# A change to a kernel

A Trainium2 kernel in raw Bass. Each change is traced through the code before it is run; then its result is given, and at the end why.

## The inputs

From the reference program:

~~~python
kernel_name = 'mk_vit_tower_postln_d2_tok_img768_r4_195dc9'
~~~

The reference program's inputs, by name, type and shape:

~~~text
x: float32 [8, 3, 128, 128]
L0_tok_w_patch: float32 [768, 192]
L0_tok_b_patch: float32 [192]
L0_tok_g1: float32 [192]
L0_tok_beta1: float32 [192]
L0_tok_w_qkv: float32 [192, 2304]
L0_tok_w_out: float32 [768, 192]
L0_tok_b_out: float32 [192]
L0_tok_g2: float32 [192]
L0_tok_beta2: float32 [192]
L0_tok_w_ff1: float32 [192, 768]
L0_tok_b_ff1: float32 [768]
L0_tok_w_ff2: float32 [768, 192]
L0_tok_b_ff2: float32 [192]
L0_attn_wq: float32 [4, 192, 192]
L0_attn_wk: float32 [4, 192, 192]
L0_attn_wv: float32 [4, 192, 192]
L0_attn_wo: float32 [4, 192, 192]
L0_attn_w_gate: float32 [192, 768]
L0_attn_w_up: float32 [192, 768]
L0_ffn_v_w: float32 [192]
L0_ffn_v_b: float32 []
L0_ffn_gate_w: float32 [192, 8]
L0_ffn_gate_b: float32 [8]
L0_ffn_w1: float32 [8, 192, 768]
L0_ffn_b1: float32 [8, 768]
L0_ffn_w2: float32 [8, 768, 192]
L0_ffn_b2: float32 [8, 192]
L0_ffn_out_w: float32 [2, 192]
L0_ffn_out_b: float32 [192]
L0_ffn_bk_scale: float32 [192]
L1_attn_log_slope: float32 [12]
L1_attn_Wq: float32 [192, 192]
L1_attn_Wk: float32 [192, 192]
L1_attn_Wv: float32 [192, 192]
L1_attn_Wo: float32 [192, 192]
L1_attn_Wg1: float32 [192, 16]
L1_attn_Wg2: float32 [16, 192]
L1_attn_ln_w: float32 [192]
L1_attn_ln_b: float32 [192]
L1_ffn_moe0_W1: float32 [192, 768]
L1_ffn_moe0_b1: float32 [768]
L1_ffn_moe0_W2: float32 [768, 192]
L1_ffn_moe0_b2: float32 [192]
L1_ffn_A1_W: float32 [5, 192, 768]
L1_ffn_A1_b: float32 [5, 768]
L1_ffn_A2_W: float32 [5, 768, 192]
L1_ffn_A2_b: float32 [5, 192]
L1_ffn_G_W: float32 [6, 192, 2]
L1_ffn_mids: int32 [64]
~~~

## The kernel

This version passes the check below. Parts that the changes do not touch are left out, as marked.

~~~python
from contextlib import ExitStack
import numpy as np
import concourse.bass as bass
from concourse import mybir
F32 = mybir.dt.float32
I32 = mybir.dt.int32
ALU = mybir.AluOpType
ACT = mybir.ActivationFunctionType
AX = mybir.AxisListType
P = 128
B, C, IMG, PATCH = 8, 3, 128, 16
GRID = IMG // PATCH
S = GRID * GRID
T = B * S
NT = T // P
D = 192
DB = D - P
CH = ((0, P), (P, DB))
H = 12
PAIRS = H // 2
DH0 = 64
DH = D // H
MLP = 768
NF = MLP // P
EA = 4
EM = 8
NCLS = 6
NC = NCLS * B
EPS = 1e-5
NEG = -1e30
R_FF1, R_MOE, R_M0, R_A1, R_LNA, R_LNB = 0, NF, NF * 9, NF * 10, NF * 15, NF * 15 + 4
NROWS = R_LNB + 4
def vit_tower(nc, a, out):
    ctx = ExitStack()
    with ctx:
# ... lines 36 to 51 left out
        ps = ctx.enter_context(nc.psum_tensor("ps", [P, 8, 512], F32))
        ident = sb("ident", [P, P])
        tok = sb("tok", [P, NT, D])
        xn = sb("xn", [P, NT, D])
        xT = sb("xT", [P, 2, T])
# ... lines 57 to 59 left out
        mv = sb("mv", [P, NT, 2])
        rstd = sb("rstd", [P, NT])
        neghalf = sb("neghalf", [P, NT])
# ... lines 63 to 65 left out
        bc = {n: sb("bc_" + n, [P, D]) for n in
# ... lines 67 to 107 left out
        gsb = take(NT, D)
# ... lines 109 to 113 left out
        NSLOT = 3
        w1s = takew(NSLOT, 2, MLP)
        w2s = takew(NSLOT, NF, D)
        m0w2 = takew(NF, D)
# ... lines 118 to 122 left out
        m0w1 = take(2, MLP)
# ... lines 124 to 127 left out
        hT = take(2, NF, T)
# ... lines 129 to 156 left out
        comb = take(NT, EM)
# ... lines 158 to 161 left out
        clsx = take(D)
# ... lines 163 to 174 left out
        chA = take(S, rows=16)
        alt = take(S, rows=16)
        chr_ = take(4, rows=16)
        chB = take(S, 2, rows=16)
        chS = take(S, 2, rows=16)
        chE = take(S, 2, rows=8)
        chG = take(2, S, rows=8)
        chQ = take(2, S, rows=8)
        chF = take(2, S, rows=8)
        names = """x_in wpatch_in rows_in bcast_in wqkv_in wout_in ff_in raw_in rawg_in small_in
# ... lines 185 to 187 left out
            wt_mm wt_act wt_dve
            var_ready rstd_ready ln_done xT_mm xT_act xT_dve
# ... lines 190 to 196 stand in the diff
            gate1_mm gate1_done gate3_mm gate3_done q3_mm q3_done k3_done v3_mm v3_done km_done
            e3_mm e3_done pv3_mm og_done decay_exp decay_done dist_ready
            xg_done cl_mm cl_sub cl_exp mcls_done hc_mm hc_add hc_done hmix_done cls_mm clsx_mm cls_out_ready
            fin_ready dve_step pool_step zero_cls""".split()
        s = {n: sem(n) for n in names}
        slot_in = [sem(f"slot_in{i}") for i in range(NSLOT)]
        def col(i):
            return colc[:, i:i + 1]
        def two(bank):
            return ps[:, bank:bank + 2, 0:2 * D]
        def two_t(bank, i):
            return ps[:, bank + i // 2, (i % 2) * D:(i % 2) * D + D]
        def pairs_of(x):
            return x.rearrange("p (a b) d -> p a (b d)", a=2)
        tok2, xn2 = pairs_of(tok[:, :, :]), pairs_of(xn[:, :, :])
# ... lines 212 to 219 left out
        def _(sp):
            def load(dst, src, name):
                sp.dma_start(dst, src).then_inc(s[name], 16)
# ... lines 223 to 262 left out
            sp.wait_ge(s["y_mm"], 1)
# ... lines 264 to 272 left out
            for e in range(EM):
                k = e % NSLOT
                if e >= NSLOT:
                    sp.wait_ge(s["y_mm"], 1 + e - NSLOT + 1)
                for c, (r0, n) in enumerate(CH):
                    sp.dma_start(w1s[0:n, k, c], a["w1"][e, r0:r0 + n]).then_inc(slot_in[k], 16)
                sp.dma_start(w2s[:, k], a["w2"][e].rearrange("(f p) n -> p f n", p=P)).then_inc(slot_in[k], 16)
                if e == NSLOT - 1:
                    sp.wait_ge(s["gu_mm"], NT)
                    sp.wait_ge(s["silu_done"], NT)
                    sp.wait_ge(s["ln_done"], 3 * NT)
# ... lines 284 to 288 left out
            for b in range(B):
                sp.wait_ge(s["fin_ready"], b // 2 + 1)
                r = S * (b % 2)
                sp.dma_start(o3[b, NCLS:S, :], xn[r + NCLS:r + S, b // 2, :]).then_inc(s["out_done"], 16)
            sp.wait_ge(s["fin_ready"], NT + 1)
            for i in range(NCLS):
                sp.dma_start(o3[:, i, :], clsx[i * B:(i + 1) * B, :]).then_inc(s["out_done"], 16)
            sp.wait_ge(s["out_done"], 16 * (B + NCLS))
        @block.gpsimd
        def _(pool):
            steps = [0]
            def link(ins):
                steps[0] += 1
                ins.then_inc(s["pool_step"], 1)
                pool.wait_ge(s["pool_step"], steps[0])
            told = {}
            def tell(ins, name):
                told[name] = told.get(name, 0) + 1
                ins.then_inc(s[name], 1)
                pool.wait_ge(s[name], told[name])
# ... lines 309 to 315 left out
            for h in range(2):
                r = slice(64 * h, 64 * h + 64)
# ... lines 318 to 322 left out
            link(pool.affine_select(out=lower, in_=lower, compare_op=ALU.is_gt, fill=0.0, base=0,
                                    pattern=[[1, EM], [-1, EM]], channel_multiplier=0))
# ... lines 325 to 327 left out
            tell(pool.memset(mcls, 0.0), "consts_made")
            pool.wait_ge(s["patch_mm"], 2)
            for k in range(2):
                for h in range(2):
# ... lines 332 to 343 stand in the diff
                    pool.wait_ge(s["bcast_in"], 7 * 16)
# ... lines 345 to 351 stand in the diff
                for e in range(EA):
# ... lines 353 to 359 stand in the diff
            link(pool.memset(vbd, 0.0))
            for k in range(2):
                for im in range(2):
                    r = slice(64 * im, 64 * im + 64)
# ... lines 364 to 366 left out
            tell(ins, "zeros_made")
            pool.wait_ge(s["decay_exp"], 1)
            for h in range(2):
                r = slice(64 * h, 64 * h + 64)
                ins = pool.affine_select(out=decay[r], in_=decay[r], compare_op=ALU.is_ge, fill=0.0, base=0,
                                         pattern=[[0, PAIRS], [1, S]], channel_multiplier=-1)
# ... lines 373 to 379 stand in the diff
            pool.wait_ge(s["gu_mm"], NT)
            link(pool.memset(q3, 0.0))
            link(pool.memset(q3b, 0.0))
            tell(pool.memset(vbd3, 0.0), "zeros_made")
            pool.wait_ge(s["chain_in"], 2)
            pool.dma_start(chE, chS[8:16]).then_inc(s["chE_in"], 16)
# ... lines 386 to 402 stand in the diff
                act.wait_ge(s["xr_T"], 2 * j + 2)
                act.activation(patch_out(2 * j + 1), patch_in(2 * j + 1), ACT.Copy).then_inc(s["xpT_act"], 1)
            def turned_weights(e):
                act.wait_ge(s["wt_mm"], e + 1)
                act.activation(wT[:, 0, e, 0:2, :], ps[:, 0, 0:2 * D].rearrange("p (a b) -> p a b", a=2), ACT.Copy)
                act.activation(wT[:, 0, e, 2, :], ps[:, 1, 0:D], ACT.Copy)
                act.activation(wT[0:DB, 1, e, 2, :], ps[0:DB, 1, D:2 * D], ACT.Copy)
                act.activation(wguT[:, e, 0, :], ps[:, 4, 0:2 * D], ACT.Copy).then_inc(s["wt_act"], 1)
            act.wait_ge(s["colc_done"], 1)
            act.wait_ge(s["xT_mm"], 1)
            act.activation(xT[:, 0, :], ps[:, 6, :], ACT.Identity, bias=col(R_LNA + 1),
                           scale=col(R_LNA)).then_inc(s["xT_act"], 1)
# ... lines 415 to 417 left out
            def pT_out(hp):
# ... lines 419 to 421 left out
                act.activation(pT0[:, hp % 2].rearrange("p a b -> p (a b)"), ps[:, 5, :],
                               ACT.Copy).then_inc(s["pT0_done"], 1)
            act.wait_ge(s["zeros_made"], 1)
            def q0_out(hp):
# ... lines 426 to 428 left out
                for h in range(2):
                    r = slice(64 * h, 64 * h + 64)
                    ins = act.activation(qbd[r, hp % 2, :, h, :],
                                         ps[r, 0, :].rearrange("p (b i) -> p b i", b=B), ACT.Copy)
# ... lines 433 to 442 left out
            turned_weights(1)
            act.wait_ge(s["xT_mm"], 2)
# ... lines 445 to 452 stand in the diff
                    act.activation(dst[:, f, :], ps[:, bank, :], func, bias=col(bias0 + f)).then_inc(s["h_act"], 1)
            hidden(ffh, R_FF1, ACT.Gelu)
            turned_weights(2)
            turned_weights(3)
            act.wait_ge(s["xT_mm"], 3)
            act.activation(xT[:, 0, :], ps[:, 6, :], ACT.Copy).then_inc(s["xT_act"], 1)
            def k_out(e):
                for c, (r0, n) in enumerate(CH):
# ... lines 461 to 463 left out
                    for g in range(n // 32):
                        r = slice(32 * g, 32 * g + 32)
                        ins = act.activation((kbdB if c else kbd)[r, :, g, :],
                                             ps[r, 4 + 2 * c, :].rearrange("p (b j) -> p b j", b=B), ACT.Copy)
# ... lines 468 to 471 left out
            def pT1_out(n):
# ... lines 473 to 475 left out
                act.activation(pT1[:, n % 2].rearrange("p (a b) c -> p a (b c)", a=2), ps[:, 0:2, 0:3 * P],
                               ACT.Copy).then_inc(s["pT1_done"], 1)
# ... lines 478 to 480 left out
            for n in range(NT * EA + 2):
# ... lines 482 to 490 left out
                if t == 1 and e >= 1:
                    act.wait_ge(s["wo1_mm"], 2 * e - 1)
                    act.activation(fT[:, e - 1, 0, :], ps[:, 2, :], ACT.Copy).then_inc(s["fT_act"], 1)
# ... lines 494 to 497 left out
            for i in range(NT):
                act.wait_ge(s["gu_mm"], i + 1)
                act.activation(gsb[:, i, :], ps[:, i, 0:D], ACT.Silu).then_inc(s["silu_done"], 1)
            act.wait_ge(s["xT_mm"], 4)
            act.activation(xT[:, 0, :], ps[:, 6, :], ACT.Copy).then_inc(s["xT_act"], 1)
            act.wait_ge(s["lg_sub"], 1)
            act.activation(lg, lg, ACT.Exp).then_inc(s["lg_exp"], 1)
            for e in range(EM):
                if e >= 2:
                    act.wait_ge(s["y_mm"], 1 + e - 1)
                hidden(hT[:, e % 2], R_MOE + NF * e, ACT.Gelu_apprx_tanh)
            act.wait_ge(s["xT_mm"], 5)
            act.activation(xT[:, 0, :], ps[:, 6, :], ACT.Copy).then_inc(s["xT_act"], 1)
            act.wait_ge(s["gate1_mm"], 1)
            act.activation(g1T, ps[0:16, 7, :], ACT.Copy).then_inc(s["gate1_done"], 1)
            act.wait_ge(s["zeros_made"], 3)
            for c, (r0, n) in enumerate(CH):
                act.wait_ge(s["q3_mm"], 2 * c + 1)
                for g in range(n // 32):
                    r = slice(32 * g, 32 * g + 32)
# ... lines 518 to 522 left out
            for j in range(B // 2):
                act.wait_ge(s["v3_mm"], j + 1)
                bank = 4 + j % 2
                for h in range(2):
                    r = slice(64 * h, 64 * h + 64)
                    src = ps[r, bank, 0:2 * D].rearrange("p (m a h d) -> p m a h d", m=2, a=PAIRS, h=2)
                    for m in range(2):
                        ins = act.activation(vbd3[r, 2 * j + m, :, h, :], src[:, m, :, h, :], ACT.Silu)
                ins.then_inc(s["v3_done"], 1)
            act.wait_ge(s["gate3_mm"], 1)
            act.activation(pairs_of(gate3), two(6), ACT.Sigmoid).then_inc(s["gate3_done"], 1)
            act.wait_ge(s["xT_mm"], 6)
            act.activation(xT[:, 0, :], ps[:, 6, :], ACT.Copy).then_inc(s["xT_act"], 1)
            act.wait_ge(s["xT_mm"], 7)
# ... lines 537 to 546 stand in the diff
            def link(ins):
                steps[0] += 1
                ins.then_inc(s["dve_step"], 1)
                dve.wait_ge(s["dve_step"], steps[0])
# ... lines 551 to 561 left out
            link(dve.tensor_copy(parity[:, 1:2], par_i[:, :]))
# ... lines 563 to 580 stand in the diff
                return lambda i: x[:, i, :]
            dve.wait_ge(s["bcast_in"], 7 * 16)
            for j in range(2):
                dve.wait_ge(s["patch_mm"], j + 1)
# ... lines 585 to 595 stand in the diff
                dve.tensor_copy(woT[0:96, :, e, :], ps[0:96, 3, 0:2 * D].rearrange("p (a b) -> p a b", a=2))
                dve.tensor_copy(wguT[0:DB, e, 1, :], ps[0:DB, 5, 0:2 * D]).then_inc(s["wt_dve"], 1)
            dve.wait_ge(s["xT_mm"], 1)
            dve.tensor_scalar(xT[0:DB, 1, :], ps[0:DB, 7, :], col(R_LNB)[0:DB], col(R_LNB + 1)[0:DB],
                              ALU.mult, ALU.add).then_inc(s["xT_dve"], 1)
# ... lines 601 to 619 left out
            def softmax0_out(hp):
# ... lines 621 to 624 left out
                dve.tensor_tensor(p0[:, k], p0[:, k], mx0[:, 1, :].unsqueeze(2).to_broadcast([P, B, S]),
                                  ALU.mult).then_inc(s["p0_done"], 1)
# ... lines 627 to 633 left out
            for hp in range(PAIRS):
# ... lines 635 to 637 left out
                out0(hp)
# ... lines 639 to 666 stand in the diff
                    if c == 0 and e >= 1:
                        dve.wait_ge(s["s1_mm"], NT * e)
                    for h in range(2):
                        ins = dve.tensor_scalar(qm[0:n, c, :, h, :],
                                                ps[0:n, 3 + 2 * c, :].rearrange("p (b i) -> p b i", b=B),
                                                parity[0:n, h:h + 1], None, ALU.mult)
                    ins.then_inc(s["qk1_dve"], 1)
            def v_out(e):
                for j in range(2):
# ... lines 676 to 678 left out
                    for im in range(2):
                        r = slice(64 * im, 64 * im + 64)
# ... lines 681 to 725 left out
            for n in range(N1 + 3):
# ... lines 727 to 738 left out
                elif t == 2 and e >= 1:
                    dve.wait_ge(s["wo1_mm"], 2 * e)
                    dve.tensor_copy(fT[0:DB, e - 1, 1, :], ps[0:DB, 2, :]).then_inc(s["fT_dve"], 1)
# ... lines 742 to 753 stand in the diff
            dve.wait_ge(s["v_mm"], 1)
            link(dve.tensor_scalar(vrow, ps[0:1, 4, :], vb[0:1], 3.0, ALU.add, ALU.min))
            link(dve.tensor_scalar(vrow, vrow, -3.0, -2.0, ALU.max, ALU.add))
# ... lines 757 to 759 left out
            gb = gateb[:, :].unsqueeze(1).to_broadcast([P, NT, EM])
            link(dve.tensor_tensor(lg, ps[:, 5, 0:NT * EM].rearrange("p (a b) -> p a b", a=NT), gb, ALU.add))
            link(dve.tensor_reduce(lmx, lg, AX.X, ALU.max))
            dve.tensor_tensor(lg, lg, lmx.unsqueeze(2).to_broadcast([P, NT, EM]),
                              ALU.subtract).then_inc(s["lg_sub"], 1)
            dve.wait_ge(s["lg_exp"], 1)
            link(dve.tensor_reduce(lmx, lg, AX.X, ALU.add))
# ... lines 767 to 782 left out
            dve.tensor_tensor(comb, comb, lmx.unsqueeze(2).to_broadcast([P, NT, EM]),
                              ALU.mult).then_inc(s["comb_done"], 1)
# ... lines 785 to 790 left out
            def chain_step(n):
# ... lines 792 to 794 left out
                link(dve.scalar_tensor_tensor(chS[:, n, :], chS[:, n - 1, :], chr_[:, 3:4], chB[:, n, :],
                                              ALU.mult, ALU.add))
            def features():
                link(dve.tensor_tensor(chS[:, :, 0], chS[:, :, 0], alt, ALU.mult))
                dve.engine_nop().then_inc(s["chain_in"], 1)
                dve.wait_ge(s["chE_in"], 16)
                dve.tensor_tensor(chG[:, 0, :], chS[0:8, :, 0], chE[:, ::-1, 0], ALU.add)
                link(dve.tensor_tensor(chG[:, 1, :], chS[0:8, :, 1], chE[:, ::-1, 1], ALU.add))
                dve.tensor_tensor(chG[:, 0, :], chG[:, 0, :], chA[0:8], ALU.subtract)
                link(dve.tensor_scalar(chG[:, 1, :], chG[:, 1, :], 1.0, None, ALU.add))
                link(dve.tensor_tensor(chQ, chG, chG, ALU.mult))
                link(dve.tensor_tensor(chQ[:, 0, :], chQ[:, 0, :], chQ[:, 1, :], ALU.add))
                link(dve.reciprocal(chQ[:, 1, :], chQ[:, 0, :]))
                dve.tensor_tensor(chF[:, 0, :], chG[:, 0, :], chQ[:, 1, :], ALU.mult)
# ... lines 809 to 824 stand in the diff
                    dve.wait_ge(s["combT_mm"], 1)
                    dve.tensor_copy(combT[0:EM], ps[0:EM, 6, :]).then_inc(s["combT_done"], 1)
                for n in range(1 + PER * e, min(S, 1 + PER * (e + 1))):
# ... lines 828 to 834 stand in the diff
            dve.wait_ge(s["xT_dve"], 5)
            for c, (r0, n) in enumerate(CH):
                ins = dve.tensor_copy(xd[0:n, c], xT[0:n, c, :].rearrange("p (b i) -> p b i", b=B)
                                      .unsqueeze(2).to_broadcast([n, B, 2, S]))
            ins.then_inc(s["xd_done"], 1)
            for c, (r0, n) in enumerate(CH):
                dve.wait_ge(s["k3_done"], c + 1)
                for h in range(2):
                    ins = dve.tensor_scalar(km3[0:n, c, :, h, :], ksb[0:n, c, :].rearrange("p (b i) -> p b i", b=B),
                                            parity[0:n, h:h + 1], None, ALU.mult)
                ins.then_inc(s["km_done"], 1)
            dve.wait_ge(s["decay_done"], 1)
            for t in range(NT):
                dve.wait_ge(s["e3_mm"], t + 1)
                ins = dve.tensor_tensor(
                    E3[t // 2][:, t % 2].rearrange("p a m i -> p m a i"),
                    ps[:, 2 * (t % 2):2 * (t % 2) + 2, 0:PAIRS * S].rearrange("p m (a i) -> p m a i", a=PAIRS),
                    decay[:, :, :].unsqueeze(1).to_broadcast([P, 2, PAIRS, S]), ALU.mult)
                ins.then_inc(s["e3_done"], 1)
            dve.wait_ge(s["gate3_done"], 1)
            dve.wait_ge(s["pv3_mm"], 1)
# ... lines 856 to 879 stand in the diff
                ins = dve.tensor_copy(xcls[0:n, c, :].rearrange("p (i b) -> p i b", i=NCLS),
                                      xT[0:n, c, :].rearrange("p (b n) -> p n b", n=S)[:, 0:NCLS, :])
# ... lines 882 to 884 left out
            for c, (r0, n) in enumerate(CH):
                for q in range(2):
                    ins = dve.tensor_tensor(xg[0:n, c, q, :].rearrange("p (i b) -> p i b", i=NCLS),
                                            xcls[0:n, c, :].rearrange("p (i b) -> p i b", i=NCLS),
                                            gwc[0:n, c, :, q:q + 1].to_broadcast([n, NCLS, B]), ALU.mult)
            ins.then_inc(s["xg_done"], 1)
            dve.wait_ge(s["cl_mm"], 1)
            cl = ps[:, 4, 0:2 * NC].rearrange("p (q n) -> p q n", q=2)
# ... lines 893 to 907 left out
            for x in range(5):
                dve.wait_ge(s["hc_mm"], x + 1)
                src = ps[:, 6 + x % 2, 0:NF * NC].rearrange("p (f n) -> p f n", f=NF)
                bias = colc[:, R_A1 + NF * x:R_A1 + NF * (x + 1)].unsqueeze(2).to_broadcast([P, NF, NC])
                dve.tensor_tensor(hcls[:, x], src, bias, ALU.add).then_inc(s["hc_add"], 1)
            dve.wait_ge(s["bcast_in"], 7 * 16)
            link(dve.tensor_tensor(tok[:, :, :], xn[:, :, :],
                                   bc["m0_b2"][:, :].unsqueeze(1).to_broadcast([P, NT, D]), ALU.add))
# ... lines 916 to 919 left out
            for i in range(NCLS):
                n = slice(i * B, (i + 1) * B)
                for first, then, g in ((i // 2, 3 + i % 2, 0), (3 + i % 2, i // 2, 1)):
# ... lines 923 to 938 stand in the diff
                return pe.matmul(o, l, r, start=start, stop=stop)
            def tr(o, i):
                k = i.shape[0]
                return pe.transpose(o, i, ident[0:k, 0:k])
            pe.wait_ge(s["ident_made"], 1)
            for j in range(2 * C):
# ... lines 945 to 947 left out
                for w in range(4):
                    ins = tr(ps[:, j, w * P:(w + 1) * P], xq[:, c, 4 * half + w, :])
# ... lines 950 to 960 left out
            tr(ps[:, 7, 384:384 + NROWS], rowc[0:NROWS, :]).then_inc(s["colc_mm"], 1)
            def turn_weights(e):
# ... lines 963 to 968 left out
                for oc, (o0, on) in enumerate(CH):
                    for m in range(3):
                        for ic, (i0, n) in enumerate(CH):
                            bank, at = ((2 if ic else 0), m * D) if m < 2 else (1, ic * D)
                            tr(ps[0:n, bank, at + o0:at + o0 + on], raw[0:on, oc, e, m, i0:i0 + n])
                    for h in range(2):
                        tr(ps[0:96, 3, h * D + o0:h * D + o0 + on], rawo[0:on, oc, e, h, :])
                    for m in range(2):
                        for ic, (i0, n) in enumerate(CH):
                            ins = tr(ps[0:n, 4 + ic, m * D + o0:m * D + o0 + on],
                                     rawg[0:on, oc, m, e * D + i0:e * D + i0 + n])
                ins.then_inc(s["wt_mm"], 1)
            def turn_tokens(x, n, normed=None):
                for i in range(NT):
                    if normed:
                        pe.wait_ge(s["ln_done"], NT * (normed - 1) + i + 1)
                    for c, (r0, rn) in enumerate(CH):
                        ins = tr(ps[0:rn, 6 + c, i * P:(i + 1) * P], x[:, i, r0:r0 + rn])
                ins.then_inc(s["xT_mm"], 1)
            def xT_ready(n):
                pe.wait_ge(s["xT_act"], n)
                pe.wait_ge(s["xT_dve"], n)
            pe.wait_ge(s["colc_done"], 1)
            turn_tokens(xn, 1, 1)
            xT_ready(1)
            pe.wait_ge(s["wqkv_in"], 32)
            def project0(hp):
                for m in range(2):
                    if hp >= 1:
                        pe.wait_ge(s["q0_done" if m == 0 else "kv0_done"], hp if m == 0 else 2 * hp - 1)
                    for c, (r0, n) in enumerate(CH):
                        at = m * H * DH0 + hp * P
                        ins = mm(ps[:, m, :], wqkv[0:n, c, at:at + P], xT[0:n, c, :], c == 0, c == 1)
# ... lines 1002 to 1049 left out
            pe.wait_ge(s["oT0_done"], PAIRS)
            pe.wait_ge(s["wout_in"], 16)
# ... lines 1052 to 1059 stand in the diff
            xT_ready(2)
            pe.wait_ge(s["wt_act"], 2)
            pe.wait_ge(s["wt_dve"], 2)
            jobs = [0]
            def up(w, tiles=range(NF)):
                for f in tiles:
                    if jobs[0] >= 4:
                        pe.wait_ge(s["h_act"], jobs[0] - 3)
                    bank = jobs[0] % 4
                    jobs[0] += 1
# ... lines 1070 to 1091 stand in the diff
            pe.wait_ge(s["wt_dve"], 4)
            pe.nop().then_inc(s["y_mm"], 1)
            def project1(e):
                for c, (r0, n) in enumerate(CH):
                    if c == 1 and e >= 1:
                        pe.wait_ge(s["s1_read"], NT * e)
                    for m in range(2):
                        for k, (k0, kn) in enumerate(CH):
                            ins = mm(ps[0:n, 3 + 2 * c + m, :], wT[0:kn, k, e, m, r0:r0 + n], xT[0:kn, k, :],
# ... lines 1101 to 1110 left out
            def scores1(n):
# ... lines 1112 to 1118 left out
                for m in range(2):
                    b, bank = 2 * t + m, 3 + 2 * (n % 2) + m
# ... lines 1121 to 1153 left out
            def join(e, c):
# ... lines 1155 to 1158 left out
                r0, n = CH[c]
# ... lines 1160 to 1206 left out
            for e in range(EM + 1):
                if e < EM:
                    pe.wait_ge(slot_in[e % NSLOT], 48 * (e // NSLOT + 1))
# ... lines 1210 to 1215 left out
                if e == EM - 1:
                    pe.wait_ge(s["chF_in"], 32)
                    pe.wait_ge(s["y_done"], EM - 2)
                    for i in range(NT):
                        mm(two_t(6, i), combT[0:EM, i * P:(i + 1) * P], b2m[0:EM], True, False)
                        ins = mm(two_t(6, i), frow[:, i * P:(i + 1) * P], ow3[0:3], False, True)
                    ins.then_inc(s["extra_mm"], 1)
                if e >= 1:
                    d = e - 1
                    if d == EM - 1:
                        pe.wait_ge(s["extra_done"], 1)
                    if d == 1:
                        pe.wait_ge(s["combT_done"], 1)
# ... lines 1229 to 1235 stand in the diff
            for c, (r0, n) in enumerate(CH):
                ins = mm(ps[0:16, 7, :], wg1[0:n, c, :], xT[0:n, c, :], c == 0, c == 1)
            ins.then_inc(s["gate1_mm"], 1)
            for c, (r0, n) in enumerate(CH):
                for m in range(2):
                    for k, (k0, kn) in enumerate(CH):
                        ins = mm(ps[0:n, 2 * c + m, :], wq3[0:kn, m, k, r0:r0 + n], xT[0:kn, k, :], k == 0, k == 1)
# ... lines 1243 to 1268 left out
            for t in range(NT):
                if t >= 2:
                    pe.wait_ge(s["e3_done"], t - 1)
                for m in range(2):
                    b, bank = 2 * t + m, 2 * (t % 2) + m
                    mm(ps[:, bank, 0:4 * S], km3[:, 0, b].rearrange("p h i -> p (h i)"),
                       q3[:, b].rearrange("p a i -> p (a i)"), True, True)
                    ins = mm(ps[:, bank, 4 * S:6 * S], km3[0:DB, 1, b].rearrange("p h i -> p (h i)"),
                             q3b[0:DB, b].rearrange("p a i -> p (a i)"), True, True)
# ... lines 1278 to 1282 left out
            turn_tokens(gate3, 6)
            xT_ready(6)
# ... lines 1285 to 1291 stand in the diff
                return xcls[0:n, c, :]
            pe.wait_ge(s["xcls_done"], 1)
            pe.wait_ge(s["m0_in"], 48)
            up(m0w1, range(2))
            pe.wait_ge(s["xg_done"], 1)
# ... lines 1297 to 1305 stand in the diff
                    for c, (r0, n) in enumerate(CH):
# ... lines 1307 to 1315 stand in the diff
            pe.wait_ge(s["hmix_done"], 1)
            for x in range(5):
                for f in range(NF):
                    mm(ps[0:NC, 3, 0:D], hmix[:, x, f, :], a2w[:, x, f, :], x == 0 and f == 0, False)
            for x in range(5):
                ins = mm(ps[0:NC, 3, 0:D], mcls[0:1, x, :], a2b[0:1, x, :], False, x == 4)
# ... lines 1322 to 1352 left out
~~~

## The check

Each version is built for the chip and then run in the instruction-level simulator with its race detector on. The run must end, and the outputs must be finite and agree with the reference within bounds. A version can fail by a data race, a semaphore race, a deadlock, NaN or inf, wrong values, a read of memory that it has not written, or a refusal by the build. The simulator fills memory that was never written with NaN and refuses most reads of bytes that still belong to an earlier tile.

## Change 1, to the kernel above

~~~diff
--- before.py
+++ after.py
@@ -190,7 +190,7 @@
             q0_mm k0_mm v0_mm q0_done kv0_done s0_mm s0_read sub0 exp0 p0_done t0_mm pT0_done
             pv0_mm oT0_done zeros_made
             tok_mm tok_done bias_added
-            h_mm h_act y_mm y_done
+            h_mm h_act y_mm y_half y_done
             qk1_mm qk1_dve qk1_act v1_mm v1_done s1_mm s1_read sub1 exp1 t1_mm pT1_done pv1_mm o1_done
             ot1_mm ot1_done wo1_mm fT_act fT_dve gu_mm silu_done
             lg_mm lg_sub lg_exp comb_done combT_mm combT_done v_mm chain_in spec_ready feat_out extra_mm extra_done
@@ -332,12 +332,15 @@
                     link(pool.memset(qbd[64 * h:64 * h + 64, k, :, 1 - h, :], 0.0))
             tell(pool.memset(qbd[64:P, 0, 0:1, 0, :], 0.0), "zeros_made")
             lns = [0]
-            def rsqrt(n=NT, rows=P):
+            def rsqrt(g, rows=P, n=2):
                 lns[0] += 1
+                i = slice(2 * g, 2 * g + n)
                 pool.wait_ge(s["var_ready"], lns[0])
-                link(pool.tensor_scalar(rstd[0:rows, 0:n], mv[0:rows, 0:n, 1], EPS, None, ALU.add))
-                tell(pool.tensor_tensor(rstd[0:rows, 0:n], rstd[0:rows, 0:n], neghalf[0:rows, 0:n], ALU.pow),
-                     "rstd_ready")
+                link(pool.tensor_scalar(rstd[0:rows, i], mv[0:rows, i, 1], EPS, None, ALU.add))
+                tell(pool.tensor_tensor(rstd[0:rows, i], rstd[0:rows, i], neghalf[0:rows, i], ALU.pow), "rstd_ready")
+            def norm():
+                rsqrt(0)
+                rsqrt(1)
             def add_bias(name, n):
                 pool.wait_ge(s["ln_done"], NT * n)
                 if n == 1:
@@ -345,7 +348,7 @@
                 for i in range(NT):
                     ins = pool.tensor_tensor(tok[:, i, :], tok[:, i, :], bc[name][:, :], ALU.add)
                 tell(ins, "bias_added")
-            rsqrt()
+            norm()
             add_bias("b_out", 1)
             pool.wait_ge(s["raw_in"], 16 * 8)
             for c, (r0, n) in enumerate(CH):
@@ -353,7 +356,7 @@
                     ins = pool.tensor_copy(rawo[0:n, c, e].rearrange("p h (a d) -> p h a d", a=PAIRS),
                                            raw[0:n, c, e, 3, :].rearrange("p (a h d) -> p h a d", a=PAIRS, h=2))
             tell(ins, "rawo_done")
-            rsqrt()
+            norm()
             add_bias("b_ff2", 2)
             link(pool.memset(kbd, 0.0))
             link(pool.memset(kbdB, 0.0))
@@ -373,7 +376,7 @@
                 if h == 0:
                     link(ins)
             tell(ins, "decay_done")
-            rsqrt()
+            norm()
             pool.wait_ge(s["chain_in"], 1)
             pool.dma_start(chA[0:8], vrow.rearrange("o (b n) -> o b n", n=S)).then_inc(s["rowmv_in"], 16)
             pool.dma_start(chA[8:16], vrev.rearrange("o (b n) -> o b n", n=S)).then_inc(s["rowmv_in"], 16)
@@ -386,17 +389,17 @@
             pool.wait_ge(s["feat_out"], 1)
             for k in range(2):
                 pool.dma_start(frow[k:k + 1].rearrange("o (b n) -> o b n", n=S), chF[:, k, :]).then_inc(s["chF_in"], 16)
-            rsqrt()
+            norm()
             pool.wait_ge(s["xT_mm"], 5)
             for i in range(NT):
                 ins = pool.tensor_tensor(xn[:, i, :], xn[:, i, :], bc["ln_b"][:, :], ALU.add)
             tell(ins, "bias_added")
-            rsqrt()
-            rsqrt()
-            pool.wait_ge(s["tok_done"], 4)
+            norm()
+            norm()
+            pool.wait_ge(s["xT_mm"], 7)
             tell(pool.memset(hmix, 0.0), "zeros_made")
-            rsqrt()
-            rsqrt(1, NC)
+            norm()
+            rsqrt(0, NC, 1)
         @block.scalar
         def _(act):
             for j in range(3):
@@ -445,8 +448,8 @@
             act.activation(xT[:, 0, :], ps[:, 6, :], ACT.Identity, bias=col(R_LNA + 3),
                            scale=col(R_LNA + 2)).then_inc(s["xT_act"], 1)
             jobs = [0]
-            def hidden(dst, bias0, func):
-                for f in range(NF):
+            def hidden(dst, bias0, func, tiles=range(NF)):
+                for f in tiles:
                     bank = jobs[0] % 4
                     jobs[0] += 1
                     act.wait_ge(s["h_mm"], jobs[0])
@@ -537,10 +540,12 @@
             act.activation(xT[:, 0, :], ps[:, 6, :], ACT.Copy).then_inc(s["xT_act"], 1)
             act.wait_ge(s["cl_sub"], 1)
             act.activation(cls_l, cls_l, ACT.Exp).then_inc(s["cl_exp"], 1)
-            hidden(hT[:, 0], R_M0, ACT.Gelu)
+            hidden(hT[:, 0], R_M0, ACT.Gelu, range(3))
             for x in range(5):
                 act.wait_ge(s["hc_add"], x + 1)
                 act.activation(hcls[:, x], hcls[:, x], ACT.Gelu).then_inc(s["hc_done"], 1)
+                if x < 3:
+                    hidden(hT[:, 0], R_M0, ACT.Gelu, range(3 + x, 4 + x))
         @block.vector
         def _(dve):
             steps = [0]
@@ -563,18 +568,20 @@
             link(dve.tensor_scalar(parity[:, 0:1], parity[:, 1:2], -1.0, 1.0, ALU.mult, ALU.add))
             link(dve.tensor_scalar(dist[:, :], dist[:, :], 0.0, None, ALU.max))
             lns = [0]
-            def moments(src, n=NT, rows=P):
-                lns[0] += 1
-                for i in range(n):
+            def moments(src, g, rows=P, n=2):
+                tiles = range(2 * g, 2 * g + n)
+                for i in tiles:
                     ins = dve.bn_stats(bn[0:rows, i, :], src(i))
                 link(ins)
-                for i in range(n):
+                for i in tiles:
                     ins = dve.bn_aggr(mv[0:rows, i, :], bn[0:rows, i, :])
                 ins.then_inc(s["var_ready"], 1)
-            def normalise(src, dst, n=NT, rows=P, done="ln_done"):
-                moments(src, n, rows)
+            def deviation():
+                lns[0] += 1
                 dve.wait_ge(s["rstd_ready"], lns[0])
-                for i in range(n):
+            def centre(src, dst, g, rows=P, n=2, done="ln_done"):
+                deviation()
+                for i in range(2 * g, 2 * g + n):
                     dve.tensor_scalar(dst(i), src(i), mv[0:rows, i, 0:1], rstd[0:rows, i:i + 1],
                                       ALU.subtract, ALU.mult).then_inc(s[done], 1)
             def of(x):
@@ -585,11 +592,13 @@
                 ins = dve.tensor_tensor(tok[:, 2 * j:2 * j + 2, :],
                                         ps[:, 6 + j, 0:2 * D].rearrange("p (a b) -> p a b", a=2),
                                         bc["b_patch"][:, :].unsqueeze(1).to_broadcast([P, 2, D]), ALU.add)
-            link(ins)
+                link(ins)
+                moments(of(tok), j)
             for h in range(2):
                 r = slice(64 * h, 64 * h + 64)
                 dve.tensor_copy(slope[r, :], slopes[r, :].rearrange("p (a h) -> p h a", h=2)[:, h])
-            normalise(of(tok), of(xn))
+            for g in range(2):
+                centre(of(tok), of(xn), g)
             def turned_weights(e):
                 dve.wait_ge(s["wt_mm"], e + 1)
                 dve.tensor_copy(wT[0:DB, 1, e, 0:2, :], ps[0:DB, 2, 0:2 * D].rearrange("p (a b) -> p a b", a=2))
@@ -639,28 +648,28 @@
                 if hp + 1 < PAIRS:
                     softmax0_out(hp + 1)
             toks = [0]
-            def residual(bank, n):
+            def residual(bank, g):
                 toks[0] += 1
-                dve.wait_ge(s["tok_mm"], n)
-                ins = dve.tensor_tensor(tok2, tok2, two(bank), ALU.add)
-                ins.then_inc(s["tok_done"], 1)
+                dve.wait_ge(s["tok_mm"], toks[0])
+                dve.tensor_tensor(tok2[:, g], tok2[:, g], ps[:, bank + g, 0:2 * D], ALU.add).then_inc(s["tok_done"], 1)
                 dve.wait_ge(s["tok_done"], toks[0])
             dve.wait_ge(s["bias_added"], 1)
-            residual(0, 1)
-            normalise(of(tok), of(xn))
+            for g in range(2):
+                residual(0, g)
+                moments(of(tok), g)
+                centre(of(tok), of(xn), g)
             turned_weights(0)
             turned_weights(1)
             dve.wait_ge(s["xT_mm"], 2)
             dve.tensor_scalar(xT[0:DB, 1, :], ps[0:DB, 7, :], col(R_LNB + 2)[0:DB], col(R_LNB + 3)[0:DB],
                               ALU.mult, ALU.add).then_inc(s["xT_dve"], 1)
             dve.wait_ge(s["bias_added"], 2)
-            residual(6, 2)
+            residual(6, 0)
+            residual(6, 1)
             turned_weights(2)
             turned_weights(3)
             dve.wait_ge(s["xT_mm"], 3)
             dve.tensor_copy(xT[0:DB, 1, :], ps[0:DB, 7, :]).then_inc(s["xT_dve"], 1)
-            toks[0] += 1
-            dve.engine_nop().then_inc(s["tok_done"], 1)
             def q_out(e):
                 for c, (r0, n) in enumerate(CH):
                     dve.wait_ge(s["qk1_mm"], 4 * e + 2 * c + 1)
@@ -742,12 +751,15 @@
                 elif t == 3 and n < N1:
                     oT_out(2 * e)
             dve.engine_nop().then_inc(s["dist_ready"], 1)
-            for i in range(NT):
-                dve.wait_ge(s["silu_done"], i + 1)
-                ins = dve.tensor_tensor(gsb[:, i, :], gsb[:, i, :], ps[:, i, D:2 * D], ALU.mult)
-            link(ins)
-            link(dve.tensor_tensor(tok[:, :, :], tok[:, :, :], gsb, ALU.add))
-            normalise(of(tok), of(xn))
+            for g in range(2):
+                for i in (2 * g, 2 * g + 1):
+                    dve.wait_ge(s["silu_done"], i + 1)
+                    ins = dve.tensor_tensor(gsb[:, i, :], gsb[:, i, :], ps[:, i, D:2 * D], ALU.mult)
+                link(ins)
+                link(dve.tensor_tensor(tok[:, 2 * g:2 * g + 2, :], tok[:, 2 * g:2 * g + 2, :],
+                                       gsb[:, 2 * g:2 * g + 2, :], ALU.add))
+                moments(of(tok), g)
+                centre(of(tok), of(xn), g)
             dve.wait_ge(s["xT_mm"], 4)
             dve.tensor_copy(xT[0:DB, 1, :], ps[0:DB, 7, :]).then_inc(s["xT_dve"], 1)
             dve.wait_ge(s["small_in"], 16 * 13)
@@ -809,16 +821,19 @@
                 link(dve.scalar_tensor_tensor(chF[:, 1, :], chG[:, 1, :], -1.0, chQ[:, 1, :], ALU.mult, ALU.mult))
                 dve.tensor_scalar(chF, chF, 10.0, -10.0, ALU.min, ALU.max).then_inc(s["feat_out"], 1)
             PER = -(-(S - 1) // (EM - 3))
+            def weighted(dst, e, i):
+                return dve.scalar_tensor_tensor(dst[:, i, :], two_t(4 + 2 * (e % 2), i), comb[:, i, e:e + 1],
+                                                xn[:, i, :], ALU.mult, ALU.add)
             for e in range(EM):
                 if e == EM - 2:
                     dve.wait_ge(s["extra_mm"], 1)
                     dve.tensor_tensor(xn2, xn2, two(6), ALU.add).then_inc(s["extra_done"], 1)
                     dve.wait_ge(s["extra_done"], 1)
-                dst = xn if e < EM - 1 else tok
+                if e == EM - 1:
+                    break
                 dve.wait_ge(s["y_mm"], 1 + e + 1)
                 for i in range(NT):
-                    ins = dve.scalar_tensor_tensor(dst[:, i, :], two_t(4 + 2 * (e % 2), i), comb[:, i, e:e + 1],
-                                                   xn[:, i, :], ALU.mult, ALU.add)
+                    ins = weighted(xn, e, i)
                 ins.then_inc(s["y_done"], 1)
                 dve.wait_ge(s["y_done"], e + 1)
                 if e == 0:
@@ -828,7 +843,12 @@
                     chain_step(n)
                 if e == EM - 4:
                     features()
-            normalise(of(tok), of(xn))
+            for g in range(2):
+                dve.wait_ge(s["y_half"], g + 1)
+                weighted(tok, EM - 1, 2 * g)
+                link(weighted(tok, EM - 1, 2 * g + 1))
+                moments(of(tok), g)
+                centre(of(tok), of(xn), g)
             dve.wait_ge(s["xT_mm"], 5)
             dve.tensor_copy(xT[0:DB, 1, :], ps[0:DB, 7, :]).then_inc(s["xT_dve"], 1)
             dve.wait_ge(s["xT_act"], 5)
@@ -856,24 +876,28 @@
             dve.tensor_tensor(pairs_of(gate3), pairs_of(gate3), two(4), ALU.mult).then_inc(s["og_done"], 1)
             dve.wait_ge(s["xT_mm"], 6)
             dve.tensor_copy(xT[0:DB, 1, :], ps[0:DB, 7, :]).then_inc(s["xT_dve"], 1)
-            dve.wait_ge(s["tok_mm"], 3)
-            moments(lambda i: two_t(0, i))
+            def branch(i):
+                return two_t(0, i)
+            for g in range(2):
+                dve.wait_ge(s["tok_mm"], 5 + g)
+                moments(branch, g)
             link(dve.engine_nop())
             for i in range(NT):
-                ins = dve.scalar_tensor_tensor(tok[:, i, :], two_t(0, i), mv[:, i, 0:1], bc["ln_w"][:, :],
+                ins = dve.scalar_tensor_tensor(tok[:, i, :], branch(i), mv[:, i, 0:1], bc["ln_w"][:, :],
                                                ALU.subtract, ALU.mult)
             link(ins)
-            dve.wait_ge(s["rstd_ready"], lns[0])
             dve.wait_ge(s["bias_added"], 3)
-            for i in range(NT):
-                ins = dve.scalar_tensor_tensor(tok[:, i, :], tok[:, i, :], rstd[:, i:i + 1], xn[:, i, :],
-                                               ALU.mult, ALU.add)
-            link(ins)
-            normalise(of(tok), of(xn))
+            for g in range(2):
+                deviation()
+                for i in (2 * g, 2 * g + 1):
+                    ins = dve.scalar_tensor_tensor(tok[:, i, :], tok[:, i, :], rstd[:, i:i + 1], xn[:, i, :],
+                                                   ALU.mult, ALU.add)
+                link(ins)
+                moments(of(tok), g)
+            for g in range(2):
+                centre(of(tok), of(xn), g)
             dve.wait_ge(s["xT_mm"], 7)
             dve.tensor_copy(xT[0:DB, 1, :], ps[0:DB, 7, :]).then_inc(s["xT_dve"], 1)
-            toks[0] += 1
-            dve.engine_nop().then_inc(s["tok_done"], 1)
             dve.wait_ge(s["xT_act"], 7)
             dve.wait_ge(s["xT_dve"], 7)
             for c, (r0, n) in enumerate(CH):
@@ -923,16 +947,17 @@
                     ins = dve.tensor_tensor(hmix[:, then, :, n], hcls[:, first, :, n],
                                             cls_m[:, g, n].unsqueeze(1).to_broadcast([P, NF, B]), ALU.mult)
             ins.then_inc(s["hmix_done"], 1)
-            toks[0] += 1
-            dve.wait_ge(s["y_mm"], 10)
-            dve.tensor_tensor(tok2, tok2, two(4), ALU.add).then_inc(s["tok_done"], 1)
-            dve.wait_ge(s["tok_done"], toks[0])
-            normalise(of(tok), of(xn), done="fin_ready")
+            for g in range(2):
+                dve.wait_ge(s["y_half"], 2 + g + 1)
+                link(dve.tensor_tensor(tok2[:, g], tok2[:, g], ps[:, 4 + g, 0:2 * D], ALU.add))
+                moments(of(tok), g)
+                centre(of(tok), of(xn), g, done="fin_ready")
             dve.wait_ge(s["clsx_mm"], 1)
             link(dve.tensor_copy(clsx[0:NC], ps[0:NC, 2, 0:D]))
             dve.wait_ge(s["cls_mm"], 1)
             link(dve.tensor_tensor(clsx[0:NC], clsx[0:NC], ps[0:NC, 3, 0:D], ALU.add))
-            normalise(lambda i: clsx[0:NC], lambda i: clsx[0:NC], 1, NC, done="fin_ready")
+            moments(lambda i: clsx[0:NC], 0, NC, 1)
+            centre(lambda i: clsx[0:NC], lambda i: clsx[0:NC], 0, NC, 1, done="fin_ready")
         @block.tensor
         def _(pe):
             def mm(o, l, r, start, stop):
@@ -1052,8 +1077,9 @@
             for i in range(NT):
                 for k in range(PAIRS):
                     ins = mm(two_t(0, i), oT0[:, k, i * P:(i + 1) * P], wout[:, k, :], k == 0, k == PAIRS - 1)
-            ins.then_inc(s["tok_mm"], 1)
-            pe.wait_ge(s["tok_done"], 1)
+                if i % 2:
+                    ins.then_inc(s["tok_mm"], 1)
+            pe.wait_ge(s["tok_done"], 2)
             turn_weights(0)
             turn_weights(1)
             turn_tokens(xn, 2, 2)
@@ -1070,22 +1096,25 @@
                     for c, (r0, n) in enumerate(CH):
                         ins = mm(ps[:, bank, :], w[0:n, c, f * P:(f + 1) * P], xT[0:n, c, :], c == 0, c == 1)
                     ins.then_inc(s["h_mm"], 1)
-            def down(h, w, bank):
+            def down(h, w, bank, halves=False):
                 for i in range(NT):
                     for f in range(NF):
                         ins = mm(two_t(bank, i), h[:, f, i * P:(i + 1) * P], w[:, f, :], f == 0, f == NF - 1)
-                ins.then_inc(s["y_mm"], 1)
-                return ins
+                    if halves and i % 2:
+                        ins.then_inc(s["y_half"], 1)
+                if not halves:
+                    ins.then_inc(s["y_mm"], 1)
             pe.wait_ge(s["ff_in"], 48)
             up(wff1)
             pe.wait_ge(s["h_act"], jobs[0])
             for i in range(NT):
                 for f in range(NF):
                     ins = mm(two_t(6, i), ffh[:, f, i * P:(i + 1) * P], wff2[:, f, :], f == 0, f == NF - 1)
-            ins.then_inc(s["tok_mm"], 1)
+                if i % 2:
+                    ins.then_inc(s["tok_mm"], 1)
             turn_weights(2)
             turn_weights(3)
-            pe.wait_ge(s["tok_done"], 2)
+            pe.wait_ge(s["tok_done"], 4)
             turn_tokens(tok, 3)
             xT_ready(3)
             pe.wait_ge(s["wt_act"], 4)
@@ -1229,7 +1258,7 @@
                     if d >= 2:
                         pe.wait_ge(s["y_done"], d - 1)
                     pe.wait_ge(s["h_act"], NF * (d + 2))
-                    down(hT[:, d % 2], w2s[:, d % NSLOT], 4 + 2 * (d % 2))
+                    down(hT[:, d % 2], w2s[:, d % NSLOT], 4 + 2 * (d % 2), halves=d == EM - 1)
             turn_tokens(xn, 5, 4)
             xT_ready(5)
             pe.wait_ge(s["s3_in"], 16 * 11)
@@ -1285,7 +1314,8 @@
             for i in range(NT):
                 for k, (k0, kn) in enumerate(CH):
                     ins = mm(two_t(0, i), xT[0:kn, k, i * P:(i + 1) * P], wq3[0:kn, 3, k, :], k == 0, k == 1)
-            ins.then_inc(s["tok_mm"], 1)
+                if i % 2:
+                    ins.then_inc(s["tok_mm"], 1)
             turn_tokens(xn, 7, 5)
             xT_ready(7)
             def cls(c, n):
@@ -1297,9 +1327,9 @@
             for c, (r0, n) in enumerate(CH):
                 ins = mm(ps[:, 4, 0:2 * NC], ones[0:n], xg[0:n, c].rearrange("p q n -> p (q n)"), c == 0, c == 1)
             ins.then_inc(s["cl_mm"], 1)
-            up(m0w1, range(2, NF))
+            up(m0w1, range(2, 3))
             pe.wait_ge(s["a_in"], 16 * 15)
-            for x in range(5):
+            def class_hidden(x):
                 if x >= 2:
                     pe.wait_ge(s["hc_add"], x - 1)
                 for f in range(NF):
@@ -1307,9 +1337,14 @@
                         ins = mm(ps[:, 6 + x % 2, f * NC:(f + 1) * NC], a1w[0:n, x, c, f * P:(f + 1) * P], cls(c, n),
                                  c == 0, c == 1)
                 ins.then_inc(s["hc_mm"], 1)
+            for x in range(3):
+                class_hidden(x)
+                up(m0w1, range(3 + x, 4 + x))
+            class_hidden(3)
+            class_hidden(4)
             pe.wait_ge(s["h_act"], jobs[0])
             pe.wait_ge(s["cl_sub"], 1)
-            down(hT[:, 0], m0w2, 4)
+            down(hT[:, 0], m0w2, 4, halves=True)
             for c, (r0, n) in enumerate(CH):
                 ins = tr(ps[0:NC, 2, r0:r0 + n], cls(c, n))
             ins.then_inc(s["clsx_mm"], 1)
~~~

### Trace

1. The diff, in order.
- Names: `y_half` is added.
- Pool: `rsqrt(g, rows, n)` handles tiles 2g and 2g+1 of `rstd`/`mv`; `norm()` is two of them. The `hmix` memset waits on `xT_mm` 7 instead of `tok_done` 4. The last call is `rsqrt(0, NC, 1)`.
- Scalar: `hidden` takes `tiles`; the M0 tiles are interleaved with the `hcls` activations.
- Vector: `normalise` is split into `moments`, `deviation` and `centre` per pair. Changed sites are patch, attention residual (banks 0,1), FF residual (6,7), `gsb` (0-3), last expert (6,7), branch (0,1), final (4,5) and the class rows. Two `tok_done` nops go.
- Tensor: `tok_mm` counts halves, the `tok_done` waits become 2 and 4, `down(..., halves)` signals `y_half`, and class hidden layers alternate with `up(m0w1)`.

2. Do the Pool and Vector counts still pair? Each `moments` increments `var_ready` once. Full norms are patch, attention, gsb, experts, branch, post-branch and final: 7 × 2 = 14, plus one class call = 15. Pool calls are seven `norm()` and one `rsqrt(0, NC, 1)`, also 15. Calls to `deviation` are 2 for patch, 2 attention, 2 gsb, 2 experts, 2 branch, 2 post-branch, 2 final and 1 class = 15. The sequences agree.

3. Can `rstd` or `mv` be overwritten too early at the branch site? Vector runs `moments(branch, 0)` and `moments(branch, 1)`, then reads the means and executes `link(ins)`. `deviation()` for g=0 waits for `rstd_ready` 9, the tiles 0,1 are read, `link(ins)` waits, and then `moments(of(tok), 0)` rewrites `mv[0:2]`. Pool's ninth pass has finished by then; its tenth touches only tiles 2,3. The eleventh needs `var_ready` 11, which comes after that link. Vector's g=1 wait is `rstd_ready` 10. This closes.

4. Attention residual: `toks` is 1 and 2, and PE increments `tok_mm` after i=1 and i=3. `two_t(0,i)` puts tiles 0,1 in bank 0 and 2,3 in bank 1, so Vector reads bank 0 while PE fills bank 1. Could the following transposes into bank 0 or 1 meet the second read? `pe.wait_ge(s["tok_done"], 2)` stands before `turn_weights(0)`. Closed.

5. FF residual: `toks` 3 and 4 meet `tok_mm` 3 and 4, with banks 6 and 7. `turn_weights` uses banks 0 to 5. `turn_tokens(tok, 3)` writes 6 and 7 behind `tok_done` 4, after both reads. The branch then waits for `tok_mm` 5 and 6, matching the third pair of increments. Closed for printed waits.

6. Gsb site: Vector reads `ps[:, i, D:2 * D]`, banks 0 to 3. The first `centre` releases tokens 0,1 before banks 2,3 are read. The turn for `xT_mm` 4 writes banks 6 and 7 by `turn_tokens`, so those transposes miss the unread banks. The call itself is left out, but its bank numbers are fixed inside the function.

7. Last expert. `down(hT[:, d % 2], w2s[...], 4 + 2 * (d % 2), halves=d == EM - 1)` with d=7 gives bank 6. Tiles 0,1 land in bank 6 and tiles 2,3 in bank 7. `y_half` reaches 1 after i=1 and 2 after i=3. Vector g=0 waits `y_half` 1, reads `two_t(6, 0)` and `two_t(6, 1)` in bank 6, links, takes moments and centres tiles 0,1. The overlap of bank 6 reads with bank 7 matmuls is legal: different banks.

8. What may PE do after that `down`? The next line is `turn_tokens(xn, 5, 4)`. Its wait is `ln_done >= NT * 3 + i + 1`: 13 for i=0, 14 for i=1, 15 and 16 for the rest. Three earlier full normalisations (patch, attention, gsb) contribute 12, so 13 is the first `centre` write of g=0, and 14 the second. For i=0 the loop over c writes `ps[0:128, 6, 0:128]` and `ps[0:64, 7, 0:128]`; for i=1, columns 128:256 of both banks.

9. Has Vector finished with bank 7 then? In order, its g=0 trip ends with the two `centre` instructions (`ln_done` 13, 14). Only afterwards, in g=1, does it wait `y_half` 2 and execute `weighted(tok, EM - 1, 2)`, which reads `two_t(6, 2)` = `ps[:, 7, 0:192]`, then tile 3 at columns 192:384. The bank 7 transposes of i=0 and i=1 therefore need nothing from the g=1 trip.

10. Is there some other order? `y_half` runs from PE to Vector and is met as soon as the down matmuls end; it says nothing about later transposes. The `extra_done` wait precedes the matmuls. `xT_mm` 5 comes after the g=1 trip in Vector's program. The PE waits inside `turn_tokens` are only the `ln_done` ones. In the old code all four `weighted` reads and a full `moments` came before the first `ln_done` of this norm, so 13 covered them; the split removed that cover. Partitions 0:64 of bank 7 thus have an unordered PE write and Vector read, overlapping in bytes: columns 0:128 with tile 2, 128:192 with tile 2 and 192:256 with tile 3. The Trainium skill's page on PSUM also says that a PE write and a Vector access in one bank and quadrant at once is a collision, which the hardware does not arbitrate.

11. Timing makes it real: once 13 is posted, PE can start while Vector is on tile 1's centring, then reads bank 7. If the transpose lands first, token data replaces expert output, but the conflict exists on any schedule.

12. Remaining sites. Post-branch centring starts after both pairs are read from banks 0,1, and `turn_tokens(xn, 7, 5)` targets 6,7. M0 jobs start at 6 + 48 = 54, so banks go 2,3,0,1,2,3, while class hidden uses 6,7. ACT's order (three tiles, then hcls 0, tile 3, hcls 1, tile 4, hcls 2, tile 5) matches PE's; `class_hidden(2)` needs only `hc_add` 1, so no cycle shows. Final `down` uses banks 4,5; later PE writes go to bank 2 or 3. `y_half` 3 and 4 match `2 + g + 1`. Printed `y_mm` waits in the loops stop at 7, below the 9 still produced. Any `y_mm` or `tok_done` wait in left-out lines cannot be judged.

13. Weighing: the counts pair and the other splits keep separate banks. The expert split lets transposes of tokens 0,1 into bank 7 run unordered with Vector's reads of tiles 2,3 there. No printed line closes it, and it depends on no data. The forecast is a data race in PSUM bank 7, with wrong values as the possible consequence behind it.

Verdict before the run: it fails with a data race (chance of passing: 4 in 100).

### Result

The version failed with a data race.

~~~text
PsumBankConflict: PSUM bank conflict (core 0): DVE READ(ps) and the earlier PE WRITE(ps) both use PSUM bank 7, partitions 0-31, and nothing orders them: the earlier instruction is PE instruction #1191 and engine DVE is only synchronized with PE instructions through #1187.
Prior Instruction I-3581 :  PE Matmult out=[dt.float32@ps_set+3712:[[4096, 64], [1, 128]]] in=[dt.float32@ident_set:[[128, 128], [1, 128]], dt.float32@xn_set+320:[[768, 128], [1, 64]]] start_tensor_calc=True stop_tensor_calc=True is_transpose=True tile_size=(128, 64) tile_position=(0, 0) 
Current Instruction I-1853 : DVE TensorScalarPtr wait:S[y_half]>=2 out=[dt.float32@tok_set+384:[[768, 128], [1, 192]]] in=[dt.float32@ps_set+3584:[[4096, 128], [1, 192]], dt.float32@small_set+710:[[3540, 128], [1, 1]], dt.float32@xn_set+384:[[768, 128], [1, 192]]] op0=AluOpType.mult reverse0=False op1=AluOpType.add reverse1=False apply_transpose=False is_tensor_scalar_addr=False is_scalar_tensor_tensor=True is_tensor_tensor_scan=False negate_second_output=False 
~~~

## Trying a fix

Steps 8 to 10 found it: PE #1191 transposes xn tile 0 into bank 7 behind `ln_done` 13, while DVE's `y_half` >= 2 read of that bank comes after. Both weighted pairs must precede the first `centre`; reordering there keeps the halves and needs no count.

~~~diff
--- before.py
+++ after.py
@@ -849,4 +849,5 @@
                 link(weighted(tok, EM - 1, 2 * g + 1))
                 moments(of(tok), g)
+            for g in range(2):
                 centre(of(tok), of(xn), g)
             dve.wait_ge(s["xT_mm"], 5)
~~~

Every Vector read of banks 6 and 7 is now completed by a link before `ln_done` 13, so each transpose of `turn_tokens(xn, 5, 4)` follows them. The order of `var_ready` and `rstd_ready` stays 7, 8, as at the patch site, and the pairs use separate parts of `bn`, `mv` and `rstd`. `y_mm` now ends at 8, and printed waits reach at most 8. The risk left is a later fault, or a wait for 9 or more in left-out lines. Chance of passing: 88 in 100.

The patched version passed the check.

The pass confirms the order at the last expert; the patched version was not run on a chip. The patch cures the fault. It gives up centring tiles 0,1, and so starting their transposes, before tiles 2,3 are read. "PE #1191 transposes xn tile 0" and "behind `ln_done` 13" are false: `xn_set+320` is tile 1, behind 14. "Both weighted pairs must precede the first `centre`" is too strong: a PE wait for `ln_done` 15 would also order the reads.

## Why change 1 failed

The deciding rule comes from the message and the Trainium skill's PSUM page: a TensorE write and a VectorE access to one bank and quadrant at once collide without arbitration. Before the change, all four reads and every `bn_stats` preceded the first centring, so `ln_done` 13 covered them. A chip could return wrong data or error 1004, depending on timing (not run).

The trace in hindsight. Steps 8 to 10 decided it, and they hold.

Step 12 is false twice. "Printed `y_mm` waits in the loops stop at 7": Vector's `1 + e + 1` at e=6 waits for 8. "The 9 still produced": the nop gives 1 and experts 0 to 6 give 7, total 8. The wait of 8 is met exactly, so the conclusion for printed waits stands.

Step 13's "the other splits keep separate banks" is false, and no step examined the patch site. There Vector reads banks 6 and 7, which `turn_tokens(xn, 1, 1)` writes; that is safe because both reads and both `moments` calls precede the first `centre`. The attention and FF residuals also read banks that PE writes next, and the `tok_done` waits of 2 and 4 order those writes, as steps 4 and 5 say.

Step 6 rested partly on a left-out call, and step 12 left unseen waits open; the pass of the patched version shows that the simulator found no fault there.

To carry over. When a stage is split so that its first part posts a semaphore earlier, check what that increment releases on the other engines. If their next accesses use a PSUM bank and quadrant that the later part has yet to access, some other wait must order the two.
